# A change to a kernel

A Trainium2 kernel in raw Bass. Each change is traced through the code before it is run; then its result is given, and at the end why.

## The inputs

The reference program's inputs, by name, type and shape:

~~~text
x: float32 [4, 512, 512]
ctx_512: float32 [4, 512, 128]
mask_SxS2_bk1: bool [512, 512]
mask_BxS2_bf0: bool [4, 512]
L0_xattn_Wq: float32 [128, 128]
L0_xattn_bq: float32 [128]
L0_xattn_Wk: float32 [128, 128]
L0_xattn_bk: float32 [128]
L0_ffn_router_w: float32 [512, 8]
L0_ffn_gate_up_w: float32 [8, 512, 512]
L0_ffn_down_w: float32 [8, 256, 512]
L0_ffn_shared_gate_w: float32 [512, 256]
L0_ffn_shared_up_w: float32 [512, 256]
L0_ffn_shared_down_w: float32 [256, 512]
~~~

## The kernel

This version passes the check below. Parts that the changes do not touch are left out, as marked.

~~~python
import numpy as np
import concourse.bass as bass
from concourse import mybir
from contextlib import ExitStack
P = 128
B, S, D, H = 4, 512, 512, 128
T = B * S
TILES = T // P
RT = S // P
KC = D // P
E, K, I = 8, 2, 256
IC = I // P
SHARED = 0
CH = 2
ROUTED = (K * T + E * (P - 1)) // P
JOBS = TILES + ROUTED
EPS = 1e-5
SCALING = float(H) ** -0.5
# ... lines 19 to 21 left out
XS = 4
X2S = 6
TS = 3
LAG = 2
AHEAD = 2
ROW = D + E
CHUNKS = 3 * (E + 1)
EARLY = 3 * (E - 1)
NC = K * TILES
CAREFUL = 8
READY = EARLY + 1
LAST = CHUNKS - 3
FIRST = TILES - LAG
# ... lines 35 to 41 stand in the diff
    xn_dram = nc.dram_tensor("xn_rows", (T, ROW), f32, kind="Internal").ap()
    xn_t = xn_dram.rearrange("(t p) d -> t p d", p=P)
    stack = ExitStack()
    with stack:
        def sem(name):
            return stack.enter_context(nc.semaphore(name))
# ... lines 48 to 54 stand in the diff
            offset = top_of[0]
            top_of[0] = (offset + int(np.prod(shape[1:])) * size[dt] + 31) // 32 * 32
            assert top_of[0] <= nc.sbuf_usable_end
            return at(offset, name, shape, dt)
        def here():
            return top_of[0]
        gu_hi_at = here()
        gu_hi = new("gu_hi", [P, E + 1, KC, 2 * I], f32r)
        dn_hi_at = here()
        dn_hi = new("dn_hi", [P, E + 1, IC, D], f32r)
        gu_lo_at = here()
        gu_lo = new("gu_lo", [P, E + 1, KC, 2 * I], bf16)
        dn_lo_at = here()
        dn_lo = new("dn_lo", [P, E + 1, IC, D], bf16)
        ctx_in = at(gu_hi_at + 6 * 8192, "ctx_in", [P, TILES, H])
        qkT = at(gu_hi_at + 7 * 8192, "qkT", [P, 2 * T])
        ctxT = at(dn_hi_at + 6 * 4096, "ctxT", [P, 2, S])
        mask_pen = at(dn_hi_at + 7 * 4096, "mask_pen", [P, RT, S], bf16)
        kpad_pen = at(dn_hi_at + 8 * 4096, "kpad_pen", [P, B, S], bf16)
        mask_in = at(gu_lo_at + 6 * 4096, "mask_in", [P, RT, S], u8)
        kpad_in = at(gu_lo_at + 6 * 4096 + 2048, "kpad_in", [P, B, S], u8)
        xn = at(gu_lo_at + 7 * 4096, "xn", [P, XS, D])
        wqk = at(dn_lo_at + 6 * 2048, "wqk", [P, 2, H])
        wqkT = at(dn_lo_at + 6 * 2048 + 1024, "wqkT", [P, 2, H])
        pen = at(dn_lo_at + 7 * 2048, "pen", [P, XS, S], bf16)
        x_hi_at = here()
        x_hi = new("x_hi", [P, TS, KC, P], f32r)
        x_lo_at = here()
# ... lines 83 to 85 left out
        h = new("h", [P, 2, I])
        h_hi = new("h_hi", [P, 2, IC, P], f32r)
        h_lo = new("h_lo", [P, 2, IC, P], f32r)
        h_bf = new("h_bf", [P, 2, IC, P], bf16)
        stage = new("stage", [P, 3, CH, D])
        x2_at = here()
        x2 = new("x2", [P, X2S, D])
        xin_at = here()
        xin = new("xin", [P, XS, D])
        new("xg_end", [P, XS * E])
        y = at(x2_at, "y", [P, XS, D])
        xg = at(xin_at, "xg", [P, XS, ROW])
        arena = [x2_at + XS * D * 4]
        def old(name, shape, dt=f32):
            offset = arena[0]
            arena[0] = (offset + int(np.prod(shape[1:])) * size[dt] + 31) // 32 * 32
            assert arena[0] <= xin_at + XS * D * 4
            return at(offset, name, shape, dt)
        oh = old("oh", [P, K, TILES * E])
        eq_at = arena[0]
        eq = old("eq", [P, TILES, E])
        lgs = old("lgs", [P, TILES, E])
# ... lines 108 to 132 stand in the diff
        jgather = new("jgather", [P, ROUTED], i32)
        jscatter = new("jscatter", [P, ROUTED], i32)
        jneed = new("jneed", [P, XS - 1, ROUTED], i32)
        efl = new("efl", [P, ROUTED])
        ohs = at(x_bf_at + 1024, "ohs", [P, (TILES + 2) * E], bf16)
        p8 = at(x_bf_at + 1024 + 288, "p8", [P, TILES, E])
        top = new("top", [P, K, TILES])
        best = new("best", [P, TILES])
        pexp = new("pexp", [P, TILES, E])
# ... lines 142 to 151 stand in the diff
        rw_lo = new("rw_lo", [P, KC, E], bf16)
        bqk = new("bqk", [P, 2])
        mhalf = new("mhalf", [P, 2])
        bn = new("bn", [P, XS, 2, 6])
        mv = new("mv", [P, XS, 2, 2])
# ... lines 157 to 163 left out
        rinv = new("rinv", [P, XS])
        spent = new("spent", [P, 1])
        zeros = at(x2_at + (X2S - 1) * D * 4, "zeros", [P, D])
        qT = qkT[:, 0:T]
        kT = qkT[:, T:2 * T]
# ... lines 169 to 185 stand in the diff
        ld_w, ld_b, ld_ctx0, ld_ctx, ld_mask, ld_rw = (
            sem("ld_w"), sem("ld_b"), sem("ld_ctx0"), sem("ld_ctx"), sem("ld_mask"), sem("ld_rw"))
        ld_x, ld_st, st_xn, st_y = sems("ld_x"), sems("ld_st", 3), sems("st_xn"), sems("st_y", X2S)
        gt_xg, add_y = sems("gt_xg"), sems("add_y")
        st_trash, st_p8 = sem("st_trash"), sem("st_p8")
        c_ident, c_half, c_table, zero_s = sem("c_ident"), sem("c_half"), sem("c_table"), sem("zero_s")
        hi_s, lo_s, lolast_s, rwhi_s, rwlo_s = sem("hi_s"), sem("lo_s"), sem("lolast_s"), sem("rwhi_s"), sem("rwlo_s")
        bq_ready, wT_ps, wT_ready, ctxT_ps, ctxT_ready, proj_ps, proj_ready = (
            sem("bq_ready"), sem("wT_ps"), sem("wT_ready"), sem("ctxT_ps"), sem("ctxT_ready"), sem("proj_ps"),
            sem("proj_ready"))
        pen_ready, pen_s = sem("pen_ready"), sem("pen_s")
        score_ps, raw_s, max_s, nbias_s, exp_s, rinv_s, x2_s = (
            sem("score_ps"), sem("raw_s"), sem("max_s"), sem("nbias_s"), sem("exp_s"), sem("rinv_s"), sem("x2_s"))
        bn1_s, bn2_s, mv1_s, mv2_s, ve_s, rstd_s, nrstd_s, nmr_s, xn_s = (
            sem("bn1_s"), sem("bn2_s"), sem("mv1_s"), sem("mv2_s"), sem("ve_s"), sem("rstd_s"), sem("nrstd_s"), sem("nmr_s"), sem("xn_s"))
        xT_ps, xhi_s, xbf_s, xlo_s, logit_ps = (
            sem("xT_ps"), sem("xhi_s"), sem("xbf_s"), sem("xlo_s"), sem("logit_ps"))
# ... lines 203 to 211 stand in the diff
        dn_src = down_w.rearrange("e (k p) d -> e p k d", p=P)
        def third(pair, c):
            place, i = c // 3, c % 3
            return pair[0][:, place, CH * i:CH * (i + 1), :] if i < 2 else pair[1][:, place]
        def chunks(s):
# ... lines 217 to 222 left out
        def _(sp):
# ... lines 224 to 231 left out
            for i in range(2):
                for half, w in enumerate((sg_w, su_w)):
                    sp.dma_start(stage[:, i, :, half * I:(half + 1) * I],
# ... lines 235 to 238 left out
            def weights(c):
                expert, i = c // 3 - 1, c % 3
                sp.wait_ge(lo_s, c - 2)
                src = gu_src[expert, :, CH * i:CH * (i + 1), :] if i < 2 else dn_src[expert]
                sp.dma_start(stage[:, i], src).then_inc(ld_st[i], 16)
# ... lines 244 to 246 left out
            def xn_store(t):
                sp.wait_ge(xn_s, t + 1)
                sp.dma_start(xn_t[t][:, 0:D], xn[:, t % XS, :]).then_inc(st_xn[t % XS], 16)
# ... lines 250 to 263 left out
            sp.wait_ge(p8_s, 2)
            sp.dma_start(xn_dram.rearrange("(t p) d -> p t d", p=P)[:, :, D:ROW], p8[:]).then_inc(st_p8, 16)
# ... lines 266 to 270 left out
        def _(pool):
            steps = [0]
            def then(ins):
                steps[0] += 1
                ins.then_inc(pool_step, 1)
                pool.wait_ge(pool_step, steps[0])
            g = nc.gpsimd
            def iota(dst, pattern, base_, mult):
                return g.iota(dst, pattern=pattern, base=base_, channel_multiplier=mult,
                              allow_small_or_imprecise_dtypes=True)
            then(g.memset(ident[:], 0.0))
            g.affine_select(out=ident[:], in_=ident[:], compare_op=ALU.not_equal, fill=1.0, base=0,
                            pattern=[[-1, P]], channel_multiplier=1).then_inc(c_ident, 1)
            g.memset(mhalf[:], -0.5).then_inc(c_half, 1)
            pool.wait_ge(c_half, 1)
            def inv_std(r, first, end, number):
                g.tensor_scalar(ve[:, r, first:end], mv[:, r, first:end, 1], EPS, None, ALU.add).then_inc(ve_s, 1)
                pool.wait_ge(ve_s, number)
                g.tensor_tensor(rstd[:, r, first:end], ve[:, r, first:end], mhalf[:, first:end], ALU.pow).then_inc(rstd_s, 1)
            def negated_std(t):
                r = (t - AHEAD) % XS
                g.tensor_scalar(nrstd[:, r:r + 1], rstd[:, r, 1:2], -1.0, None, ALU.mult).then_inc(nrstd_s, 1)
# ... lines 293 to 295 left out
            def pair_inv_std(s):
# ... lines 297 to 301 left out
                if s < TILES - 1:
                    g.tensor_scalar(nmr[:, s % XS:s % XS + 1], mv[:, s % XS, 0, 0:1], rstd[:, s % XS, 0:1], -1.0,
                                    ALU.mult, ALU.mult).then_inc(nmr_s, 1)
                if BIAS <= s + AHEAD < TILES:
                    negated_std(s + AHEAD)
            def penalty(t):
                if t >= XS:
                    pool.wait_ge(max_s, t - XS + 1)
                g.tensor_tensor(pen[:, t % XS, :], mask_pen[:, t % RT, :], kpad_pen[:, t // RT, :],
                                ALU.add).then_inc(pen_s, 1)
            def low_part(c):
                pool.wait_ge(hi_s, c + 1)
                g.tensor_tensor(third((gu_lo, dn_lo), c), stage[:, c % 3], third((gu_hi, dn_hi), c).bitcast(f32),
                                ALU.subtract).then_inc(lo_s, 1)
# ... lines 316 to 322 left out
            g.dma_start(out_t[TILES:TILES + XS].rearrange("r p d -> p r d"),
                        zeros[:].unsqueeze(1).to_broadcast([P, XS, D])).then_inc(st_trash, 16)
# ... lines 325 to 332 left out
            for s in range(TILES):
# ... lines 334 to 341 left out
                    low_part(c)
                if s == 4:
                    iota(idx8[:], [[-1, E]], E, 0)
                    iota(k128[:], [[P, TILES]], 0, 0)
                    iota(iotap[:], [[1, P]], 0, 0)
# ... lines 347 to 358 stand in the diff
                    g.affine_select(out=triangle[:], in_=triangle[:], compare_op=ALU.is_gt, fill=0.0, base=0,
                                    pattern=[[1, P]], channel_multiplier=-1).then_inc(c_table, 1)
            pool.wait_ge(pexp_s, TILES)
            g.tensor_scalar(p8[:], pexp[:], BIG, 1.0, ALU.min, ALU.add).then_inc(p8_s, 1)
            def gather(n):
                r = n % XS
                if n < TILES + XS:
                    pool.wait_ge(table_s, 1)
                else:
                    pool.wait_ge(h_s, n - XS + 1)
                g.indirect_dma_start(
                    out=xg[:, r, :], out_offset=None, in_=xn_dram,
                    in_offset=bass.IndirectOffsetOnAxis(ap=jgather[:, n - TILES:n - TILES + 1], axis=0),
                    bounds_check=T - 1).then_inc(gt_xg[r], 16)
            def needed(n, d):
                return pool.value_load(jneed[0:1, d - 1, n - TILES:n - TILES + 1], min_val=16,
                                       max_val=16 * (ROUTED // XS + 1))
            def scatter(n):
                r, turn = n % XS, (n - TILES) // XS
                first = n < TILES + 2 * XS - 1
                need = [] if first else [needed(n, d) for d in range(1, XS)]
                pool.wait_ge(y_s, n + 1)
                for d in range(1, XS):
                    if not first:
                        pool.wait_ge(add_y[(n - d) % XS], need[d - 1])
                    elif n - d >= TILES:
                        pool.wait_ge(add_y[(n - d) % XS], 16 * ((n - d - TILES) // XS + 1))
                g.indirect_dma_start(
                    out=out, out_offset=bass.IndirectOffsetOnAxis(ap=jscatter[:, n - TILES:n - TILES + 1], axis=0),
                    in_=y[:, r, :], in_offset=None, bounds_check=T + XS * P - 1, compute_op=ALU.add).then_inc(add_y[r], 16)
# ... lines 389 to 398 left out
            pool.wait_ge(scatter_s, 1)
            pool.wait_ge(need_s, XS - 1)
# ... lines 401 to 407 left out
        def _(act):
# ... lines 409 to 415 left out
            def ctx_copy(b):
# ... lines 417 to 419 left out
                a.copy(ctxT[:, b % 2, :], ps_ctxT[:]).then_inc(ctxT_ready, 1)
            def projections(b):
                for w, dst in enumerate((qT, kT)):
# ... lines 423 to 425 left out
            def expo(s):
                if s >= BIAS:
                    act.wait_ge(nrstd_s, s + 1 - BIAS)
                    act.wait_ge(max_s, s + 1)
                    a.mul(nbias[:, s % XS:s % XS + 1], rowmax[:, s % XS:s % XS + 1],
# ... lines 431 to 434 left out
            def high_part(c):
                act.wait_ge(ld_st[c % 3], 16 * (c // 3 + (2 if c % 3 < 2 else 1)))
                a.copy(third((gu_hi, dn_hi), c), stage[:, c % 3]).then_inc(hi_s, 1)
            def half_tanh(n):
# ... lines 439 to 441 left out
                a.activation(h[:, n % 2, :], ps_g(n)[:, 0:I], ACT.Tanh, scale=0.5).then_inc(act_s, 1)
            def x_high(n):
                act.wait_ge(xT_ps, n + 1)
                if n >= TS:
                    act.wait_ge(g_ps, n - TS + 1)
                    act.wait_ge(logit_ps, min(n - TS + 1, TILES))
                a.copy(x_hi[:, n % TS], rows_T(n)).then_inc(xhi_s, 1)
                a.copy(x_bf[:, n % TS], rows_T(n)).then_inc(xbf_s, 1)
            def h_high(n):
# ... lines 451 to 457 stand in the diff
                act.wait_ge(logit_ps, t + 1)
                a.activation(pexp[:, t, :], ps_logit[:, E * t:E * (t + 1)], ACT.Exp, scale=-1.0).then_inc(pexp_s, 1)
            def normal(s):
                act.wait_ge(nmr_s, s + 1)
# ... lines 462 to 467 left out
            a.copy(wqkT[:].rearrange("p w o -> p (w o)"), ps_wT[:, 0:2 * H]).then_inc(wT_ready, 1)
            ctx_copy(0)
            act.wait_ge(ld_b, 32)
            a.mul(bqk[:, 0:1], bqk[:, 0:1], SCALING).then_inc(bq_ready, 1)
# ... lines 472 to 475 left out
            a.copy(rw_hi[:], rw[:]).then_inc(rwhi_s, 1)
# ... lines 477 to 503 left out
            chosen_exp(FIRST - 1)
            h_high(FIRST - 1)
            x_high(TILES - 1)
            chosen_exp(TILES - 2)
            late_high(EARLY + 1)
            late_high(EARLY + 2)
            act.wait_ge(lgs_s, 2)
            chosen_exp(TILES - 1)
            half_tanh(TILES - 2)
# ... lines 513 to 527 stand in the diff
                act.wait_ge(hT_ps, n - 1)
                a.activation(h[:, n % 2, :], ps_g(n)[:, 0:I], ACT.Silu,
                             scale=xg[:, n % XS, bass.ds(e + (D - 1), 1)]).then_inc(act_s, 1)
            h_high(TILES - 2)
            h_high(TILES - 1)
            x_high(TILES)
            act.wait_ge(expert_s, 1)
# ... lines 535 to 544 left out
        def _(dve):
# ... lines 546 to 560 left out
            def raw_scores(t):
                dve.wait_ge(score_ps, t + 1)
                dve.wait_ge(mv1_s, t + 1)
                v.scalar_tensor_tensor(ps_score[t % 2][:], xin[:, t % XS, :], mv[:, (t - AHEAD) % XS, 1, 0:1],
                                       ps_score[t % 2][:], ALU.subtract, ALU.mult).then_inc(raw_s, 1)
            def mask_and_max(t):
                dve.wait_ge(raw_s, t + 1)
                dve.wait_ge(pen_s, t + 1)
                v.tensor_tensor_reduce(out=ps_score[t % 2][:], in0=ps_score[t % 2][:], in1=pen[:, t % XS, :], scale=1.0,
                                       scalar=MASKED / 2, op0=ALU.add, op1=ALU.max,
                                       accum_out=rowmax[:, t % XS:t % XS + 1]).then_inc(max_s, 1)
            def neg_max(t):
                dve.wait_ge(max_s, t + 1)
                dve.wait_ge(rstd_s, t + 1)
                v.tensor_scalar(nbias[:, t % XS:t % XS + 1], rowmax[:, t % XS:t % XS + 1],
                                rstd[:, (t - AHEAD) % XS, 1:2], -1.0, ALU.mult, ALU.mult).then_inc(nbias_s, 1)
# ... lines 577 to 579 left out
            def residual(t):
# ... lines 581 to 583 left out
                elif t == X2S - 1:
                    dve.wait_ge(st_trash, 16)
                v.scalar_tensor_tensor(x2[:, t % X2S, :], ps_score[t % 2][:], rinv[:, t % XS:t % XS + 1],
                                       xin[:, t % XS, :], ALU.mult, ALU.add).then_inc(x2_s, 1)
            def x_low(n):
                dve.wait_ge(xbf_s, n + 1)
                if n >= TS:
                    dve.wait_ge(g_ps, n - TS + 1)
                    dve.wait_ge(logit_ps, min(n - TS + 1, TILES))
                v.tensor_tensor(x_lo[:, n % TS], rows_T(n), x_hi[:, n % TS].bitcast(f32), ALU.subtract).then_inc(xlo_s, 1)
            def h_low(n):
# ... lines 595 to 601 stand in the diff
                v.scalar_tensor_tensor(h[:, n % 2, :], h[:, n % 2, :], 1.0, ps_g(n)[:, 0:I], ALU.add,
                                       ALU.mult).then_inc(sm_s, 1)
                dve.wait_ge(sm_s, n + 1)
                v.scalar_tensor_tensor(h[:, n % 2, :], ps_g(n)[:, I:2 * I], 0.5, h[:, n % 2, :], ALU.mult,
                                       ALU.mult).then_inc(h_s, 1)
            def y_shared(n):
                dve.wait_ge(y_ps, n + 1)
                dve.wait_ge(xn_s, n + 1)
                v.tensor_tensor(x2[:, n % X2S, :], ps_y(n)[:], x2[:, n % X2S, :], ALU.add).then_inc(y_s, 1)
            dve.wait_ge(ld_mask, 32)
            v.tensor_scalar(mask_pen[:], mask_in[:], MASKED, None, ALU.mult).then_inc(pen_ready, 1)
            x_stats(0)
            x_mean(0)
            v.tensor_scalar(kpad_pen[:], kpad_in[:], MASKED, None, ALU.mult).then_inc(pen_ready, 1)
# ... lines 616 to 618 left out
            v.tensor_tensor(rw_lo[:], rw[:], rw_hi[:].bitcast(f32), ALU.subtract).then_inc(rwlo_s, 1)
            for s in range(TILES):
# ... lines 621 to 625 left out
                if j >= 0:
                    x_low(j)
                if s + AHEAD < TILES:
                    x_stats(s + AHEAD)
                if j >= 1:
                    h_low(j - 1)
# ... lines 632 to 640 left out
                if s < TILES - 1:
                    x2_stats(s)
                    if j >= 1:
                        y_shared(j - 1)
                    x2_mean(s)
            steps = [0]
            def then(ins):
                steps[0] += 1
                ins.then_inc(dve_step, 1)
                dve.wait_ge(dve_step, steps[0])
            def wide(column, shape):
                return column.unsqueeze(2).to_broadcast(shape)
            def fetch(part, first, end):
                dve.wait_ge(logit_ps, end)
                if part == 0:
                    dve.wait_ge(pexp_s, end)
                    dve.wait_ge(st_y[(TILES - X2S) % X2S], stored_y(TILES - X2S))
                else:
                    dve.wait_ge(pexp_s, end - 1)
                    dve.wait_ge(st_y[(TILES - X2S + 1) % X2S], stored_y(TILES - X2S + 1))
                v.tensor_copy(lgs[:, first:end, :].rearrange("p t e -> p (t e)"), ps_logit[:, E * first:E * end]).then_inc(lgs_s, 1)
                dve.wait_ge(lgs_s, part + 1)
            def choose(k, first, end):
                n = end - first
                src = lgs[:, first:end, :]
                ids = idx8[:].unsqueeze(1).to_broadcast([P, n, E])
                chosen = oh[:, k].rearrange("p (t e) -> p t e", e=E)[:, first:end, :]
                then(v.tensor_reduce(top[:, k, first:end], src, X, ALU.max))
                then(v.tensor_tensor(eq[:, first:end, :], src, wide(top[:, k, first:end], [P, n, E]), ALU.is_equal))
                then(v.tensor_tensor(eq[:, first:end, :], eq[:, first:end, :], ids, ALU.mult))
                then(v.tensor_reduce(best[:, first:end], eq[:, first:end, :], X, ALU.max))
# ... lines 672 to 682 stand in the diff
                dve.wait_ge(st_xn[t % XS], stored_xn(t - XS))
                dve.wait_ge(xT_ps, t - XS + 1)
                v.tensor_scalar(xn[:, t % XS, :], x2[:, t % X2S, :], mv[:, t % XS, 0, 0:1], rstd[:, t % XS, 0:1],
                                ALU.subtract, ALU.mult).then_inc(xn_s, 1)
            def weights_of_choices():
                dve.wait_ge(p8_s, 1)
                v.reciprocal(p8[:], p8[:]).then_inc(p8_s, 1)
# ... lines 690 to 702 stand in the diff
                    then(v.tensor_reduce(slot[:], both2[:].rearrange("p k (t e) -> p (k t) e", e=E), X, ALU.add))
                v.tensor_scalar(job[:], slot[:], 7, None, ALU.logical_shift_right)
                then(v.tensor_scalar(row[:], slot[:], P - 1, None, ALU.bitwise_and))
                then(v.tensor_copy(jobf[:], job[:]))
                v.tensor_copy(rowf[:], row[:]).then_inc(row_s, 1)
# ... lines 708 to 725 stand in the diff
            def scatter_waits():
                for d in range(1, XS):
# ... lines 728 to 740 stand in the diff
                    dve.wait_ge(st_xn[t % XS], stored_xn(t))
                    dve.wait_ge(xT_ps, t + 1)
                else:
                    dve.wait_ge(max_s, TILES)
# ... lines 745 to 779 stand in the diff
                e = dve.value_load(jexpert[0:1, n - TILES:n - TILES + 1], min_val=1, max_val=E)
                dve.wait_ge(act_s, n + 1)
                v.scalar_tensor_tensor(h[:, n % 2, :], ps_g(n)[:, I:2 * I], xg[:, n % XS, bass.ds(e + (D - 1), 1)],
                                       h[:, n % 2, :], ALU.mult, ALU.mult).then_inc(h_s, 1)
            def y_routed(n):
# ... lines 785 to 790 left out
            x_low(TILES)
            for n in range(TILES, JOBS):
                if n > TILES:
                    h_low(n - 1)
# ... lines 795 to 797 left out
                if n + 1 < JOBS:
                    x_low(n + 1)
                if n > TILES:
                    y_routed(n - 1)
            h_low(JOBS - 1)
            y_routed(JOBS - 1)
        @block.tensor
        def _(pe):
            tn = nc.tensor
            def ctx_transpose(b):
# ... lines 808 to 810 left out
                for r in range(RT):
                    last = tn.transpose(ps_ctxT[:, r * P:(r + 1) * P], ctx_in[:, b * RT + r, :], ident[:])
                last.then_inc(ctxT_ps, 1)
            def projections(b):
# ... lines 815 to 817 left out
                for w in range(2):
                    if b:
                        pe.wait_ge(proj_ready, 2 * b - 1 + w)
                    tn.matmul(ps_proj[w][:], wqkT[:, w, :], ctxT[:, b % 2, :], start=True, stop=True).then_inc(proj_ps, 1)
# ... lines 822 to 827 left out
            def xn_transpose(t):
                pe.wait_ge(xn_s, t + 1)
                if t:
                    pe.wait_ge(xbf_s, t)
                    pe.wait_ge(xlo_s, t)
                for k in range(KC):
                    last = tn.transpose(ps_xT[0][:, k * P:(k + 1) * P], xn[:, t % XS, k * P:(k + 1) * P], ident[:])
                last.then_inc(xT_ps, 1)
            def logits(t):
                if t == 0:
                    pe.wait_ge(rwlo_s, 1)
                else:
                    pe.wait_ge(pexp_s, t)
# ... lines 841 to 847 left out
                for k in range(KC):
                    last = tn.matmul(dst, x_hi[:, t % TS, k, :], rw_hi[:, k, :], start=False, stop=(k == KC - 1))
                last.then_inc(logit_ps, 1)
# ... lines 851 to 864 left out
            def logit_product(t, i):
                dst = ps_logit[:, E * t:E * (t + 1)]
                x_part = x_hi if i < KC else x_lo
                last = tn.matmul(dst, x_part[:, t % TS, i % KC, :], rw_hi[:, i % KC, :], start=(i == 0),
                                 stop=(i == 2 * KC - 1))
                if i < KC:
                    tn.matmul(dst, x_bf[:, t % TS, i, :], rw_lo[:, i, :], start=False, stop=False)
                if i == 2 * KC - 1:
                    last.then_inc(logit_ps, 1)
            def gate_up_low_and_logits(n, e):
                pe.wait_ge(pexp_s, n)
                pe.wait_ge(xbf_s, n + 1)
                for k in range(KC):
                    logit_product(n, k)
                    tn.matmul(ps_g(n)[:], x_bf[:, n % TS, k, :], gu_lo[:, e, k, :], start=False, stop=False)
            def down_and_logits(n, e, t):
# ... lines 881 to 883 left out
                for c in range(IC):
                    tn.matmul(ps_y(n)[:], h_hi[:, n % 2, c, :], dn_hi[:, e, c, :], start=(c == 0), stop=False)
                pe.wait_ge(hbf_s, n + 1)
                for c in range(IC):
                    logit_product(t, KC + c)
                    tn.matmul(ps_y(n)[:], h_bf[:, n % 2, c, :], dn_lo[:, e, c, :], start=False, stop=False)
                pe.wait_ge(hlo_s, n + 1)
                for c in range(IC):
                    last = tn.matmul(ps_y(n)[:], h_lo[:, n % 2, c, :], dn_hi[:, e, c, :], start=False, stop=(c == IC - 1))
                last.then_inc(y_ps, 1)
                for k in range(IC, KC):
                    logit_product(t, KC + k)
            def gate_up_rest(n, e):
                pe.wait_ge(xlo_s, n + 1)
                for k in range(KC):
                    last = tn.matmul(ps_g(n)[:], x_lo[:, n % TS, k, :], gu_hi[:, e, k, :], start=False, stop=(k == KC - 1))
# ... lines 900 to 910 stand in the diff
                if n == FIRST - 1:
                    pe.wait_ge(x2_s, TILES)
                elif n >= FIRST:
                    pe.wait_ge(y_s, n - 1)
                elif n:
                    pe.wait_ge(y_s, n)
                for c in range(IC):
                    tn.matmul(ps_y(n)[:], h_hi[:, n % 2, c, :], dn_hi[:, e, c, :], start=(c == 0), stop=False)
                pe.wait_ge(hbf_s, n + 1)
                for c in range(IC):
                    tn.matmul(ps_y(n)[:], h_bf[:, n % 2, c, :], dn_lo[:, e, c, :], start=False, stop=False)
                pe.wait_ge(hlo_s, n + 1)
                for c in range(IC):
# ... lines 924 to 930 stand in the diff
                    tn.matmul(ps_rank[:, d * E:], ones[:], ohs[:, E:(TILES + 2 - d) * E], start=False, stop=False)
                last = tn.matmul(ps_rank, triangle[:], ohs[:, E:], start=False, stop=True)
                last.then_inc(rank_ps, 1)
            def job_rows(part):
# ... lines 935 to 942 stand in the diff
                    tn.transpose(bank[2][:, 0:P], ident[:], ident[:])
            pe.wait_ge(c_ident, 1)
            pe.wait_ge(ld_w, 32)
            for w in range(2):
                last = tn.transpose(ps_wT[:, w * H:(w + 1) * H], wqk[:, w, :], ident[:])
            last.then_inc(wT_ps, 1)
# ... lines 949 to 952 left out
            for s in range(TILES):
# ... lines 954 to 960 left out
                if j >= 0:
                    gate_up_high(j, SHARED)
                    if 1 <= j < FIRST - 1:
                        gate_up_low_and_logits(j, SHARED)
                    else:
                        gate_up_low(j, SHARED)
                if s + 1 < TILES:
                    scores(s + 1)
                if j >= 0:
                    gate_up_rest(j, SHARED)
                if s >= 1:
                    xn_transpose(s - 1)
                if 1 <= j < FIRST - 1:
                    down_and_logits(j - 1, SHARED, j)
                elif j >= 1:
                    down(j - 1, SHARED)
                if 0 <= j < FIRST - 1:
                    h_transpose(j)
                if j == 0:
# ... lines 980 to 1008 stand in the diff
                if n > TILES + 1:
                    pe.wait_ge(xbf_s, n - 1)
                    pe.wait_ge(xlo_s, n - 1)
                elif n == TILES:
                    pe.wait_ge(xbf_s, TILES)
                    pe.wait_ge(xlo_s, TILES)
                for k in range(KC):
                    last = tn.transpose(ps_xT[n % 2][:, k * P:(k + 1) * P], xg[:, n % XS, k * P:(k + 1) * P], ident[:])
                last.then_inc(xT_ps, 1)
            pe.wait_ge(expert_s, 1)
            x_transpose(TILES)
            before = None
            for n in range(TILES, JOBS):
# ... lines 1022 to 1029 left out
                if n > TILES:
                    h_transpose(n - 1)
# ... lines 1032 to 1035 left out
                if n > TILES:
                    down(n - 1, before)
                before = e
            h_transpose(JOBS - 1)
# ... lines 1040 to 1056 left out
~~~

## The check

Each version is built for the chip and then run in the instruction-level simulator with its race detector on. The run must end, and the outputs must be finite and agree with the reference within bounds. A version can fail by a data race, a semaphore race, a deadlock, NaN or inf, wrong values, a read of memory that it has not written, or a refusal by the build. The simulator fills memory that was never written with NaN and refuses most reads of bytes that still belong to an earlier tile. The race detector takes semaphore waits and drains, with what follows from them, as order. Queue order serves between TensorE's matmuls and transposes, except in the row-tile case below; on another engine it does not order a compute instruction's write after an earlier compute instruction's read, whatever the distance. It also counts as data races, when nothing orders them, two engines on one PSUM bank and 32-partition quadrant, reads included; two matmuls from different row tiles of one tiling mode into one bank and quadrant; and two Pool instructions in which different Q7 cores both read or both write the same 16 partitions, the cores being counted from each operand's start partition. A wait on an engine's compute instruction covers its earlier compute instructions. Most reads of SBUF or PSUM bytes last written under another tensor's name are refused, padding included.

## Change 1, to the kernel above

~~~diff
--- before.py
+++ after.py
@@ -35,7 +35,7 @@
 BIAS = 7
 def build(nc, x, ctx, mask, kpad, wq, bq, wk, bk, router_w, gate_up_w, down_w, sg_w, su_w, sd_w, out):
     f32r = mybir.dt.float32r
-    f32, bf16, i32, u8 = mybir.dt.float32, mybir.dt.bfloat16, mybir.dt.int32, mybir.dt.uint8
+    f32, bf16, f16, i32, u8 = mybir.dt.float32, mybir.dt.bfloat16, mybir.dt.float16, mybir.dt.int32, mybir.dt.uint8
     ALU, ACT, X = mybir.AluOpType, mybir.ActivationFunctionType, mybir.AxisListType.X
     x_t = x.rearrange("b (r p) d -> (b r) p d", p=P)
     out_t = out.rearrange("(t p) d -> t p d", p=P)
@@ -48,7 +48,7 @@
         def sems(name, n=XS):
             return [sem(f"{name}{i}") for i in range(n)]
         top_of = [(nc.sbuf_base + 31) // 32 * 32]
-        size = {f32: 4, f32r: 4, bf16: 2, i32: 4, u8: 1}
+        size = {f32: 4, f32r: 4, bf16: 2, f16: 2, i32: 4, u8: 1}
         def at(offset, name, shape, dt=f32):
             return nc.alloc_sbuf_tensor_at(name, shape, dt, offset=offset, align_bytes=32)
         def new(name, shape, dt=f32):
@@ -108,25 +108,24 @@
         both = at(eq_at, "both", [P, K, TILES * E])
         both2_at = arena[0]
         both2 = old("both2", [P, K, TILES * E])
-        amap = at(both2_at, "amap", [P, 2, ROUTED])
-        tok = at(both2_at + 320, "tok", [P, ROUTED])
-        hole = at(both2_at + 480, "hole", [P, ROUTED])
+        hole = at(both2_at, "hole", [P, ROUTED])
+        as_large = at(both2_at, "as_large", [P, 2, E, E])
         place = old("place", [P, TILES, E])
         other = at(arena[0], "other", [P, XS - 1, ROUTED])
+        larger = at(arena[0], "larger", [P, 2, E, E])
         cmp = old("cmp", [P, E, TILES])
-        ecmp = old("ecmp", [P, ROUTED, E], bf16)
-        G = old("G", [P, NC, ROUTED], bf16)
-        R = old("R", [P, NC, 2, ROUTED], bf16)
-        OB = [at(x_hi_at + 2048, "OB0", [P, NC // 4, P], bf16), at(x_lo_at + 2048, "OB1", [P, NC // 4, P], bf16)]
+        ecmp = at(x2_at + XS * D * 4, "ecmp", [P, ROUTED, E], bf16)
+        G = old("G", [P, NC, ROUTED], f16)
+        rowf = old("rowf", [P, NC])
+        OB = at(gu_hi_at + 8 * 8192, "OB", [P, NC, P], f16)
         ident = new("ident", [P, P])
         ones = new("ones", [P, P], bf16)
         triangle = new("triangle", [P, P], bf16)
-        iotap = new("iotap", [P, P], bf16)
+        iotap = new("iotap", [P, P], f16)
         idx8 = new("idx8", [P, E])
         k128 = new("k128", [P, TILES])
         jcol = new("jcol", [P, ROUTED])
         jlow = new("jlow", [P, CAREFUL], i32)
-        tok1 = new("tok1", [P, 1])
         pidx = new("pidx", [P, ROUTED + 1])
         turns16 = new("turns16", [P, ROUTED + 1])
         jexpert = new("jexpert", [P, ROUTED], i32)
@@ -142,10 +141,12 @@
         slot = new("slot", [P, NC], i32)
         job = new("job", [P, NC], i32)
         row = new("row", [P, NC], i32)
-        rowf = new("rowf", [P, NC], bf16)
-        jobf = new("jobf", [P, NC], bf16)
-        jcolb = new("jcolb", [P, ROUTED], bf16)
-        ntile = [new(f"ntile{i}", [P, 4 + E]) for i in range(4)]
+        jobf = new("jobf", [P, NC], f16)
+        tokens = new("tokens", [P, NC])
+        below = new("below", [P, E, E])
+        jcolb = new("jcolb", [P, ROUTED], f16)
+        ntile = new("ntile", [P, 4 + E])
+        ends = new("ends", [P, E])
         base = new("base", [P, E])
         rw = new("rw", [P, KC, E])
         rw_hi = new("rw_hi", [P, KC, E], f32r)
@@ -169,17 +170,18 @@
         bank = [stack.enter_context(nc.psum_tensor(f"bank{i}", [P, 512], f32)) for i in range(8)]
         ps_score = bank[0:2]
         ps_xT = bank[2:4]
-        ps_hT = bank[5]
         ps_wT = bank[3]
         ps_ctxT = bank[4]
         ps_proj = bank[5:7]
         ps_logit = bank[7][:, 0:TILES * E]
         ps_rank = bank[7][:, TILES * E:(2 * TILES + 1) * E]
-        ps_map = bank[7][:, (2 * TILES + 1) * E:(2 * TILES + 1) * E + 2 * ROUTED]
+        ps_map = bank[7][:, (2 * TILES + 1) * E:(2 * TILES + 1) * E + ROUTED]
         def ps_g(n):
             return bank[0] if n >= TILES - 1 and n % 2 else bank[4]
         def ps_y(n):
             return bank[1] if n >= FIRST - 1 and n % 2 else bank[6]
+        def ps_hT(n):
+            return bank[7] if n == TILES - 1 else bank[5]
         def rows_T(n):
             src = ps_xT[n % 2 if n >= TILES else 0]
             return src[:].rearrange("p (k t) -> p k t", k=KC)
@@ -203,9 +205,9 @@
         g_ps, act_s, sm_s, h_s, hT_ps, hhi_s, hbf_s, hlo_s, y_ps, y_s = (
             sem("g_ps"), sem("act_s"), sem("sm_s"), sem("h_s"), sem("hT_ps"), sem("hhi_s"), sem("hbf_s"), sem("hlo_s"),
             sem("y_ps"), sem("y_s"))
-        lgs_s, pexp_s, p8_s, ohs_s, rank_ps, G_s, R0_s, R1_s, OB_s, map_ps, map_s, expert_s, row_s, table_s, scatter_s, need_s = (
-            sem("lgs_s"), sem("pexp_s"), sem("p8_s"), sem("ohs_s"), sem("rank_ps"), sem("G_s"), sem("R0_s"), sem("R1_s"),
-            sem("OB_s"), sem("map_ps"), sem("map_s"), sem("expert_s"), sem("row_s"), sem("table_s"), sem("scatter_s"), sem("need_s"))
+        lgs_s, pexp_s, p8_s, oh_s, ohs_s, rank_ps, G_s, OB_s, map_ps, expert_s, row_s, table_s, scatter_s, need_s = (
+            sem("lgs_s"), sem("pexp_s"), sem("p8_s"), sem("oh_s"), sem("ohs_s"), sem("rank_ps"), sem("G_s"),
+            sem("OB_s"), sem("map_ps"), sem("expert_s"), sem("row_s"), sem("table_s"), sem("scatter_s"), sem("need_s"))
         pool_step, dve_step = sem("pool_step"), sem("dve_step")
         block = stack.enter_context(nc.Block())
         gu_src = gate_up_w.rearrange("e (k p) f -> e p k f", p=P)
@@ -347,12 +349,14 @@
                 if s == 5:
                     iota(jcol[:], [[1, ROUTED]], 0, 0)
                     iota(jcolb[:], [[1, ROUTED]], 0, 0)
-                    iota(tok1[:], [[0, 1]], 1, 1)
+                    iota(tokens[:], [[0, K], [P, TILES]], 1, 1)
                 if s == 6:
                     iota(turns16[:], [[16, (ROUTED + 1) // XS], [0, XS]], 0, 0)
                     iota(pidx[:], [[0, (ROUTED + 1) // XS], [P, XS]], T + 1, 1)
-                    for i in range(4):
-                        g.memset(ntile[i][:], 0.0)
+                    g.memset(ntile[:], 0.0)
+                    then(g.memset(below[:], 1.0))
+                    g.affine_select(out=below[:], in_=below[:], compare_op=ALU.is_gt, fill=0.0, base=0,
+                                    pattern=[[1, E], [-1, E]], channel_multiplier=0)
                 if s == 7:
                     g.memset(ones[:], 1.0)
                     then(g.memset(triangle[:], 1.0))
@@ -451,7 +455,7 @@
                 act.wait_ge(hT_ps, n + 1)
                 if n >= 2:
                     act.wait_ge(y_ps, n - 1)
-                bank_ = ps_hT[:, 0:I].rearrange("p (c t) -> p c t", c=IC)
+                bank_ = ps_hT(n)[:, 0:I].rearrange("p (c t) -> p c t", c=IC)
                 a.copy(h_hi[:, n % 2], bank_).then_inc(hhi_s, 1)
                 a.copy(h_bf[:, n % 2], bank_).then_inc(hbf_s, 1)
             def chosen_exp(t):
@@ -513,15 +517,8 @@
             half_tanh(TILES - 1)
             act.wait_ge(c_half, 1)
             a.activation(spent[:], mhalf[:, 0:1], ACT.Silu)
-            act.wait_ge(G_s, 1)
-            for t in range(TILES):
-                last = a.mul(R[:].rearrange("p (k t) m j -> p k t m j", k=K)[:, :, t, 1, :],
-                             G[:].rearrange("p (k t) j -> p k t j", k=K)[:, :, t, :], float(P * t))
-                if t % (TILES // 2) == TILES // 2 - 1:
-                    last.then_inc(R0_s, 1)
+            act.wait_ge(map_ps, 4)
             late_high(EARLY + 3)
-            act.wait_ge(map_ps, 4)
-            a.copy(amap[:].rearrange("p a j -> p (a j)"), ps_map).then_inc(map_s, 1)
             def silu(n):
                 e = act.value_load(jexpert[0:1, n - TILES:n - TILES + 1], min_val=1, max_val=E)
                 act.wait_ge(g_ps, n + 1)
@@ -595,7 +592,7 @@
                 dve.wait_ge(hbf_s, n + 1)
                 if n >= 2:
                     dve.wait_ge(y_ps, n - 1)
-                v.tensor_tensor(h_lo[:, n % 2], ps_hT[:, 0:I].rearrange("p (c t) -> p c t", c=IC),
+                v.tensor_tensor(h_lo[:, n % 2], ps_hT(n)[:, 0:I].rearrange("p (c t) -> p c t", c=IC),
                                 h_hi[:, n % 2].bitcast(f32), ALU.subtract).then_inc(hlo_s, 1)
             def gated_shared(n):
                 dve.wait_ge(act_s, n + 1)
@@ -672,11 +669,29 @@
                 then(v.tensor_tensor(chosen, ids, wide(best[:, first:end], [P, n, E]), ALU.is_equal))
                 if k == 0:
                     then(v.scalar_tensor_tensor(src, chosen, -BIG, src, ALU.mult, ALU.add))
-            def chosen_sum():
+            def sum_of_choices(first, end):
+                v.tensor_tensor(ohs[:, (first + 1) * E:(end + 1) * E], oh[:, 0, first * E:end * E], oh[:, 1, first * E:end * E],
+                                ALU.add).then_inc(ohs_s, 1)
+            def clear_ends():
                 dve.wait_ge(g_ps, FIRST)
+                dve.wait_ge(logit_ps, FIRST)
                 v.memset(ohs[:, 0:E], 0.0)
                 v.memset(ohs[:, (TILES + 1) * E:], 0.0)
-                v.tensor_tensor(ohs[:, E:(TILES + 1) * E], oh[:, 0], oh[:, 1], ALU.add).then_inc(ohs_s, 1)
+            def choose_both(first, end):
+                n = end - first
+                src = lgs[:, first:end, :]
+                seen = src.unsqueeze(2).to_broadcast([P, n, E, E])
+                own = src.unsqueeze(3).to_broadcast([P, n, E, E])
+                v.tensor_tensor(larger[:], seen, own, ALU.is_gt)
+                then(v.tensor_tensor(as_large[:], seen, own, ALU.is_ge))
+                then(v.tensor_tensor(as_large[:], as_large[:], below[:].unsqueeze(1).to_broadcast([P, n, E, E]), ALU.mult))
+                then(v.tensor_tensor(larger[:], larger[:], as_large[:], ALU.max))
+                then(v.tensor_reduce(eq[:, first:end, :], larger[:], X, ALU.add))
+                v.tensor_scalar(ohs[:, (first + 1) * E:(end + 1) * E].rearrange("p (t e) -> p t e", e=E),
+                                eq[:, first:end, :], float(K), None, ALU.is_lt).then_inc(ohs_s, 1)
+                for k in range(K):
+                    v.tensor_scalar(oh[:, k].rearrange("p (t e) -> p t e", e=E)[:, first:end, :], eq[:, first:end, :],
+                                    float(k), None, ALU.is_equal).then_inc(oh_s, 1)
             def last_normal():
                 t = TILES - 1
                 dve.wait_ge(rstd_s, t + AHEAD + 1)
@@ -690,13 +705,12 @@
             def count():
                 dve.wait_ge(rank_ps, 1)
                 then(v.tensor_tensor(cmp[:], wide(ps_rank[:, TILES * E:], [P, E, TILES]), k128[:].unsqueeze(1).to_broadcast([P, E, TILES]), ALU.is_gt))
-                then(v.tensor_reduce(ntile[0][:, 4:], cmp[:], X, ALU.add))
-                for i, d in enumerate((1, 2, 4)):
-                    then(v.tensor_tensor(ntile[i + 1][:, 4:], ntile[i][:, 4:], ntile[i][:, 4 - d:4 - d + E], ALU.add))
-                then(v.tensor_tensor(base[:], ntile[3][:, 4:], ntile[0][:, 4:], ALU.subtract))
+                then(v.tensor_reduce(ntile[:, 4:], cmp[:], X, ALU.add))
+                then(v.tensor_tensor_scan(base[:], ones[:, 0:E], ntile[:, 3:3 + E], 0.0, ALU.mult, ALU.add))
                 then(v.scalar_tensor_tensor(place[:], base[:].unsqueeze(1).to_broadcast([P, TILES, E]), float(P),
                                             ps_rank[:, 0:TILES * E].rearrange("p (t e) -> p t e", e=E), ALU.mult, ALU.add))
             def place_of_choice():
+                dve.wait_ge(oh_s, K)
                 then(v.tensor_tensor(both2[:], oh[:], place[:].rearrange("p t e -> p (t e)").unsqueeze(1).to_broadcast(
                     [P, K, TILES * E]), ALU.mult))
                 with nc.allow_low_precision("whole numbers"):
@@ -708,18 +722,15 @@
             def job_of_choice():
                 v.tensor_tensor(G[:], wide(jobf[:], [P, NC, ROUTED]), jcolb[:].unsqueeze(1).to_broadcast([P, NC, ROUTED]),
                                 ALU.is_equal).then_inc(G_s, 1)
-                dve.wait_ge(G_s, 1)
-                v.tensor_scalar(R[:, :, 0, :], G[:], tok1[:], None, ALU.mult).then_inc(R1_s, 1)
             def row_of_choice(part):
-                n = NC // 4
-                if part >= 2:
-                    dve.wait_ge(map_ps, part - 1)
                 dve.wait_ge(row_s, 1)
-                v.tensor_tensor(OB[part % 2][:], iotap[:].unsqueeze(1).to_broadcast([P, n, P]),
-                                wide(rowf[:, part * n:(part + 1) * n], [P, n, P]), ALU.is_equal).then_inc(OB_s, 1)
+                for i in range(part * NC // 4, (part + 1) * NC // 4):
+                    last = v.tensor_scalar(OB[:, i, :], iotap[:], rowf[:, i:i + 1], tokens[:, i:i + 1], ALU.is_equal, ALU.mult)
+                last.then_inc(OB_s, 1)
             def job_experts():
+                then(v.tensor_tensor(ends[:], base[:], ntile[:, 4:], ALU.add))
                 then(v.tensor_tensor(ecmp[:], wide(jcol[:], [P, ROUTED, E]),
-                                     ntile[3][:, 4:].unsqueeze(1).to_broadcast([P, ROUTED, E]), ALU.is_ge))
+                                     ends[:].unsqueeze(1).to_broadcast([P, ROUTED, E]), ALU.is_ge))
                 then(v.tensor_reduce(efl[:], ecmp[:], X, ALU.add))
                 then(v.tensor_scalar(jexpert[:], efl[:], float(E - 1), 1.0, ALU.min, ALU.add))
                 v.tensor_scalar(jlow[:], jexpert[:, 0:CAREFUL], 3.0, 3.0, ALU.mult, ALU.add).then_inc(expert_s, 1)
@@ -728,13 +739,13 @@
                     then(v.tensor_tensor(other[:, d - 1, d:], efl[:, d:], efl[:, 0:ROUTED - d], ALU.not_equal))
                     v.scalar_tensor_tensor(jneed[:, d - 1, d:], other[:, d - 1, d:], 16.0, turns16[:, 0:ROUTED - d],
                                            ALU.mult, ALU.add).then_inc(need_s, 1)
-            def tables():
-                dve.wait_ge(map_s, 1)
-                then(v.tensor_tensor(tok[:], amap[:, 0], amap[:, 1], ALU.add))
-                v.tensor_scalar(jgather[:], tok[:], -1.0, 0.0, ALU.add, ALU.max).then_inc(table_s, 1)
-                then(v.tensor_scalar(hole[:], tok[:], 0.0, None, ALU.is_equal))
+            def rows_to_gather():
+                dve.wait_ge(map_ps, 4)
+                v.tensor_scalar(jgather[:], ps_map, -1.0, 0.0, ALU.add, ALU.max).then_inc(table_s, 1)
+            def rows_to_scatter():
+                then(v.tensor_scalar(hole[:], ps_map, 0.0, None, ALU.is_equal))
                 then(v.tensor_tensor(hole[:], hole[:], pidx[:, 0:ROUTED], ALU.mult))
-                v.scalar_tensor_tensor(jscatter[:], tok[:], -1.0, hole[:], ALU.add, ALU.add).then_inc(scatter_s, 1)
+                v.scalar_tensor_tensor(jscatter[:], ps_map, -1.0, hole[:], ALU.add, ALU.add).then_inc(scatter_s, 1)
             def last_low(c):
                 if c % 3 < 2:
                     t = TILES - 2 + c % 3
@@ -745,35 +756,34 @@
                 dve.wait_ge(hi_s, c + 1)
                 v.tensor_tensor(third((gu_lo, dn_lo), c), stage[:, c % 3], third((gu_hi, dn_hi), c).bitcast(f32),
                                 ALU.subtract).then_inc(lolast_s, 1)
+            last_normal()
+            x_low(TILES - 2)
             fetch(0, 0, FIRST)
-            x_low(TILES - 2)
-            last_normal()
             choose(0, 0, FIRST)
-            h_low(FIRST - 1)
             x_low(TILES - 1)
             choose(1, 0, FIRST)
+            clear_ends()
+            sum_of_choices(0, FIRST)
             fetch(1, FIRST, TILES)
-            choose(0, FIRST, TILES)
-            choose(1, FIRST, TILES)
-            chosen_sum()
+            choose_both(FIRST, TILES)
             weights_of_choices()
             count()
             place_of_choice()
             job_of_choice()
-            row_of_choice(0)
-            row_of_choice(1)
-            row_of_choice(2)
-            row_of_choice(3)
-            job_experts()
-            tables()
+            for part in range(4):
+                row_of_choice(part)
+            rows_to_gather()
+            h_low(FIRST - 1)
             gated_shared(TILES - 2)
+            rows_to_scatter()
             gated_shared(TILES - 1)
             y_shared(FIRST - 2)
+            job_experts()
             h_low(TILES - 2)
+            y_shared(FIRST - 1)
+            h_low(TILES - 1)
             scatter_waits()
-            y_shared(FIRST - 1)
             last_low(LAST)
-            h_low(TILES - 1)
             y_shared(TILES - 2)
             y_shared(TILES - 1)
             def gated(n):
@@ -900,11 +910,14 @@
                 last.then_inc(g_ps, 1)
             def h_transpose(n):
                 pe.wait_ge(h_s, n + 1)
-                if n:
+                if n == TILES:
+                    pe.wait_ge(hlo_s, n - 1)
+                    pe.wait_ge(hbf_s, n - 1)
+                elif n and n != TILES - 1:
                     pe.wait_ge(hlo_s, n)
                     pe.wait_ge(hbf_s, n)
                 for c in range(IC):
-                    last = tn.transpose(ps_hT[:, c * P:(c + 1) * P], h[:, n % 2, c * P:(c + 1) * P], ident[:])
+                    last = tn.transpose(ps_hT(n)[:, c * P:(c + 1) * P], h[:, n % 2, c * P:(c + 1) * P], ident[:])
                 last.then_inc(hT_ps, 1)
             def down(n, e):
                 pe.wait_ge(hhi_s, n + 1)
@@ -924,7 +937,7 @@
                     last = tn.matmul(ps_y(n)[:], h_lo[:, n % 2, c, :], dn_hi[:, e, c, :], start=False, stop=(c == IC - 1))
                 last.then_inc(y_ps, 1)
             def ranks():
-                pe.wait_ge(ohs_s, 1)
+                pe.wait_ge(ohs_s, 2)
                 pe.wait_ge(c_table, 1)
                 tn.matmul(ps_rank, ones[:], ohs[:, 0:(TILES + 1) * E], start=True, stop=False)
                 for d in range(2, TILES + 1):
@@ -935,8 +948,7 @@
                 n = NC // 4
                 pe.wait_ge(OB_s, part + 1)
                 for i in range(part * n, (part + 1) * n):
-                    last = tn.matmul(ps_map, OB[part % 2][:, i - part * n, :], R[:, i].rearrange("p m j -> p (m j)"),
-                                     start=(i == 0), stop=(i == NC - 1))
+                    last = tn.matmul(ps_map, OB[:, i, :], G[:, i], start=(i == 0), stop=(i == NC - 1))
                 last.then_inc(map_ps, 1)
             def keep_busy(count):
                 for _ in range(count):
@@ -980,29 +992,28 @@
                     logits(j)
             logits(FIRST - 1)
             h_transpose(FIRST - 1)
+            xn_transpose(TILES - 1)
             gate_up_high(TILES - 2, SHARED)
-            xn_transpose(TILES - 1)
             pe.wait_ge(lgs_s, 1)
             logits(TILES - 2)
             gate_up_low(TILES - 2, SHARED)
             logits(TILES - 1)
             gate_up_rest(TILES - 2, SHARED)
             gate_up_high(TILES - 1, SHARED)
-            down(FIRST - 1, SHARED)
             pe.wait_ge(pexp_s, TILES)
             ranks()
             gate_up_low(TILES - 1, SHARED)
             gate_up_rest(TILES - 1, SHARED)
-            keep_busy(28)
-            pe.wait_ge(R1_s, 1)
+            keep_busy(20)
+            pe.wait_ge(G_s, 1)
             for part in range(4):
-                pe.wait_ge(R0_s, min(part + 1, 2))
                 job_rows(part)
-                keep_busy(4)
-            keep_busy(6)
+                keep_busy(5)
+            down(FIRST - 1, SHARED)
             h_transpose(TILES - 2)
+            pe.wait_ge(scatter_s, 1)
+            h_transpose(TILES - 1)
             down(TILES - 2, SHARED)
-            h_transpose(TILES - 1)
             down(TILES - 1, SHARED)
             def x_transpose(n):
                 pe.wait_ge(gt_xg[n % XS], 16 * ((n - TILES) // XS + 1))
~~~

### Trace

1. Hunks in order.
- Dtype f16 and its size entry.
- Arena: `amap`, `tok` and `R` go; `hole` and `as_large` sit on `both2`, `larger` on `cmp`, `ecmp` on `oh`; `G` is f16; `rowf` (f32) joins the arena; one `OB` goes to gu_hi slot 8.
- New `tokens`, `below`, `ends`; a single `ntile`.
- PSUM: `ps_map` is halved; `ps_hT(n)` is bank 7 for n = 15, else bank 5.
- Semaphores: `oh_s` added; `R0_s`, `R1_s`, `map_s` removed.
- Pool: builds `tokens`, `below`, `ntile`.
- ACT: the R products and the amap copy go; `late_high(24)` waits `map_ps` 4.
- DVE: two-part `ohs`, `choose_both`, scan in `count`, `row_of_choice` with tokens, split tables, new order.
- PE: waits of `h_transpose` and `ranks`, `job_rows`, and the final order.

2. Arena bytes, with ROUTED = 5112 // 128 = 39, NC = 32, JOBS = 55. From x2 slot 4: oh 0–1024, eq to 1536, lgs to 2048, both2 to 3072, place to 3584, cmp to 4096, G (32·39·2 = 2496) to 6592, rowf to 6720. The limit is 12288. `larger` and `as_large` take 512 each, `hole` 156, `ecmp` 624. All fit. The other allocations grow by about 128 bytes net; the total cannot be formed.

3. Are slots 4 and 5 of x2 free? Tile 10 is in slot 4, and `fetch(0)` waits `st_y[4]`. Tile 11 is in slot 5, and `fetch(1)` waits `st_y[5]` before `choose_both` writes `larger` and `as_large`. y uses slots 0–3 only. G and rowf lie in xin slots 0–1, whose tiles 12 and 13 were read by DVE before many completed waits.

4. Can gather 16 overwrite G (xg slot 0 is arena bytes 4096–6176) or gather 17 overwrite rowf? Gathers 16–19 wait `table_s` 1, set by `rows_to_gather` after `dve.wait_ge(map_ps, 4)`. Those matmuls have then read G, and they waited for `OB_s`, so rowf is read too.

5. OB is 32·128·2 = 8192 bytes at gu_hi slot 8. qkT is 16384 bytes from slot 7, so kT is slot 8. The last reader is scores(15), ordered by `score_ps` 16, which `raw_scores(15)` awaited. The next writer is chunk 24, place 8: `act.wait_ge(map_ps, 4)` stands before `late_high(EARLY + 3)`, and chunks 25 and 26 follow on ACT. Closed.

6. Token map. `iota(tokens[:], [[0, K], [P, TILES]], 1, 1)` gives p + 1 + 128t at k·16 + t, from 1 to 2048; f16 holds all of these exactly. G is 0 or 1, and PSUM adds in fp32. The sum over p of OB[p, row]·G[p, job] is token + 1, or 0 for a hole. `rows_to_gather` takes max(map − 1, 0); scatter adds T + 1 + … at holes. Both pointer scalars, `rowf` and `tokens`, are f32; the Trainium skill's page on DVE scalar operands demands one shared dtype, which explains the change to `rowf`.

7. `choose_both(14, 16)`: seen[t,a,b] = src[b], own = src[a]. `larger` counts src[b] > src[a]. `below` keeps 1 where a − b > 0, so equal scores with a lower index count. eq is the rank; < 2 gives ohs, == k gives oh[k]. The old choice took the highest idx8 = 8 − e, thus the lowest index on ties: the same. lgs rows 14 and 15 are untouched by `choose`. The patterns have at most three free dimensions, and every dependent read follows a `then`. The first `larger` write has no `then`, but the next instruction's wait covers it.

8. Who orders Pool's `below`, `tokens` and `ntile` before DVE? The final `affine_select` on `below` at s = 6 has no increment. Later Pool increments do: `last_normal` waits `rstd_s` 18, which covers earlier Pool instructions. Inside Pool, the memset of `below` is waited by `then` first. `ones` reaches the scan through `c_table`, PE, and `rank_ps`.

9. ohs: `clear_ends` waits `g_ps` 14 and `logit_ps` 14, so x_bf slot 1 (tile 13) has been read. `sum_of_choices(0, 14)` writes columns 8–120, `choose_both` 120–136, memsets 0–8 and 136–144. PE waits `ohs_s` 2. oh is complete at `oh_s` 2 before `place_of_choice`.

10. Scan: base[e] = base[e−1]·1 + ntile[3+e], with ntile[3] = 0 by memset: exclusive prefix sums. `ends` = base + counts matches the old inclusive `ntile[3]`. `ecmp` overwrites oh in `job_experts`, after the `then` on both2 that read oh.

11. Bank 7. Logits 14 and 15 wait `lgs_s` 1 and `pexp_s`. `ranks` waits `pexp_s` 16, and `ohs_s` 2 follows fetch(1). `job_rows` waits `OB_s`, after DVE's last rank read; its start clears the bits only once the rank group is done. Can h_transpose(15) collide with reads of ps_map? `pe.wait_ge(scatter_s, 1)` precedes it, and `jscatter` is the last reader. h_high(15) reads after `hT_ps` 16, and h_low(15) waits `hbf_s` 16, so ACT and DVE do not meet there either.

12. Bank 5. h_transpose(14) waits `hlo_s` 14 and `hbf_s` 14. h_transpose(15) skips them, being in bank 7. h_transpose(16) returns to bank 5 and waits 15 of each, covering h(14); h_transpose(17) waits 17. Does keep_busy on bank 2 collide? `gate_up_rest(15)` waited `xlo_s` 16, so readers of bank 2 are done.

13. Deadlock, followed as a chain.
- PE xn_transpose(15) needs `xn_s` 16 and `xlo_s` 15, from DVE's first two calls; x_low(14) needs xn_transpose(14), in the loop. `last_normal` needs Pool's rstd, whose producing lines are partly left out; nothing printed ties that to `fetch`.
- logits(14) needs `lgs_s` 1, from fetch(0), after logits(13). x_low(15) follows choose(0) and needs only earlier g_ps and logits. ACT's chosen_exp(14) leads to logits(15), fetch(1), `lgs_s` 2, chosen_exp(15), ranks.
- DVE runs through OB to `map_ps` 4, releasing ACT. h_low(13) then gives `hlo_s` 14 for down(13), whose `x2_s` 16 is met.
- gated(14) lets h_transpose(14) go. `scatter_s` and gated(15) let h_transpose(15) go. down(14) needs y_shared(12), which needs only down(12) from the loop, then h_low(14). down(15) needs `y_s` 14 and `hlo_s` 16, from y_shared(13) and h_low(15).
- h_high(15) and h_low(15) wait `y_ps` 14 from down(13), which protects h_hi, h_bf and h_lo slot 1. No cycle.

14. Removed waits. ACT's `G_s`, `R0_s`, `R1_s` and `map_s` go with R and amap; no printed line still names them. x_high(16) no longer meets an OB in x_hi; ohs readers precede `xT_ps` 17.

15. Weighing: no fault was found. The riskiest new access is h_transpose(15) into bank 7 beside the ps_map reads, closed by `pe.wait_ge(scatter_s, 1)`; next is OB over kT, closed by `score_ps` 16, with chunk 24 over OB closed by `act.wait_ge(map_ps, 4)`. The remaining doubt is in left-out waits and builder checks on f16 and four-dimensional operands. The forecast is a pass.

Verdict before the run: it passes the check (chance of passing: 84 in 100).

### Result

The version passed the check.

## Why change 1 passed

A near version failed with a data race:

~~~text
RaceCondition: Single-core race (core 0)
WRITE(ecmp_88) without proper synchronization with prior op WRITE(xg_76) that updates gt_xg0 to 16, but this WRITE only waited on gt_xg0 >= 0. The prior op is SDMA packets on SWDGE queue 0 (qPoolDynamic) engines 0,1,2,3,4,5,6,7,8,9,10,11,12,13,14,15 (#1 on engine 0).
Prior Instruction I-532 :  PL DMACopy out=[dt.float32@xg_76_set:[[2080, 128], [1, 520]]] in=[dt.float32@xn_rows_set:[[520, 2048], [1, 520]], dt.int32@jgather_103_set:[[39, 128], [1, 1]], R[Pool_val_2047_530]] queue=qPoolDynamic mode=Copy oob_is_err=True cce_op=AluOpType.bypass single_packet=False ant_dge_precooked=False  update:S[gt_xg0]+=16
[cut]
~~~

From that version to this one:

~~~diff
--- before.py
+++ after.py
@@ -115,5 +115,5 @@
         larger = at(arena[0], "larger", [P, 2, E, E])
         cmp = old("cmp", [P, E, TILES])
-        ecmp = old("ecmp", [P, ROUTED, E], bf16)
+        ecmp = at(x2_at + XS * D * 4, "ecmp", [P, ROUTED, E], bf16)
         G = old("G", [P, NC, ROUTED], f16)
         rowf = old("rowf", [P, NC])
~~~

The risk is in the new order: `rows_to_gather()` raises `table_s`, which lets Pool issue gather 16 into `xg` slot 0, and only later does `job_experts()` write `ecmp`. No DVE wait on `gt_xg` stands between them, so `ecmp` must lie outside `xg`.

`arena` starts at x2 slot 4, so `xin_at` is arena byte 4096, and `xg` slot 0 is bytes 4096 to 6176 (ROW is 520 f32, thus 2080 bytes; the message's out pattern shows the 520, and its 2080 is the partition step of 4·520 elements). In the near version, `ecmp = old("ecmp", [P, ROUTED, E], bf16)` follows `cmp`, which ends at 4096. Its 39·8·2 = 624 bytes fall at 4096 to 4720, inside slot 0. The message names exactly that pair: WRITE(ecmp_88) against gather I-532, with `gt_xg0 >= 0` waited.

Here `ecmp = at(x2_at + XS * D * 4, ...)` puts it at bytes 0 to 624, over `oh`, below `xg` and above `y` (x2 slots 0 to 3). The last read of `oh` is the `then` multiply into `both2`, already awaited. `G` and `rowf` do lie under `xg`, but `dve.wait_ge(map_ps, 4)` precedes `table_s`. The deciding rule, that a DMA's write and an engine's write to the same bytes need proper synchronization, is in the message; the byte overlap is from the code.

On a chip. No chip run of this version is shown, and a pass in the simulator leaves that open.

The trace in hindsight. The forecast was right. Steps 1, 4 and 10 hold the deciding facts: `ecmp` on `oh`, slot 0 at 4096–6176, and "ecmp overwrites oh in `job_experts`, after the `then` on both2". Gather against the late `ecmp` write was not asked: step 4 asked it of `G` and `rowf` only, and step 15 named bank 7 as riskiest.

Step 13 is false in "needs only earlier g_ps and logits": `x_low(15)` also has `dve.wait_ge(xbf_s, n + 1)`, thus `xbf_s` 16, from `x_high(15)` after xn_transpose(15). That chain still closes. The same step's "needs only down(12) from the loop" leaves out `dve.wait_ge(xn_s, n + 1)` in `y_shared`, which is met by then.

Step 14 is false in "no printed line still names them": `G_s` stays, raised in `job_of_choice` and waited for by the new `pe.wait_ge(G_s, 1)`. Only `R0_s`, `R1_s` and `map_s` are gone, and of the four only the wait on `G_s` was ACT's.

Step 13 rested on left-out Pool lines for `rstd_s`, and step 2 left the space total unformed. The pass settles these for the simulator and build, with the doubts on f16 and operand shapes.

To carry over. When a change reorders table building so that a gather is released earlier, list every scratch buffer written after the release and check its bytes against the gather's destination, not only the buffers read before it.
